# A change to a kernel

A Trainium2 kernel in raw Bass for eight cores. Each change is traced through the code before it is run; then its result is given, and at the end why.

## The inputs

From the reference program:

~~~python
kernel_name = 'mk_conv_preact_d2_conv_nchw2048_r2_bb03f7'
~~~

The reference program's inputs, by name, type and shape, before any split over the cores:

~~~text
x: float32 [4, 1024, 32, 32]
L0_conv_w_hw: float32 [32, 32, 1, 1]
L0_conv_b_hw: float32 [32]
L0_conv_gn_w: float32 [32]
L0_conv_gn_b: float32 [32]
L0_conv_w_b1: float32 [32, 32, 3, 3]
L0_conv_b_b1: float32 [32]
L0_conv_a_b1: float32 [1]
L0_conv_w_b2: float32 [32, 32, 3, 3]
L0_conv_b_b2: float32 [32]
L0_conv_a_b2: float32 [1]
L0_conv_w_cat: float32 [32, 64, 1, 1]
L0_conv_b_cat: float32 [32]
L1_conv_w_hw: float32 [32, 32, 1, 1]
L1_conv_b_hw: float32 [32]
L1_conv_gn_w: float32 [32]
L1_conv_gn_b: float32 [32]
L1_conv_w_b1: float32 [32, 32, 3, 3]
L1_conv_b_b1: float32 [32]
L1_conv_a_b1: float32 [1]
L1_conv_w_b2: float32 [32, 32, 3, 3]
L1_conv_b_b2: float32 [32]
L1_conv_a_b2: float32 [1]
L1_conv_w_cat: float32 [32, 64, 1, 1]
L1_conv_b_cat: float32 [32]
~~~

## The kernel

This version passes the check below. Parts that the changes do not touch are left out, as marked.

~~~python
from contextlib import ExitStack
import numpy as np
import concourse.bass as bass
from concourse import mybir
from concourse.alu_op_type import AluOpType as ALU
ACT = mybir.ActivationFunctionType
F32 = mybir.dt.float32
F16 = mybir.dt.float16
BF16 = mybir.dt.bfloat16
I32 = mybir.dt.int32
AX = mybir.AxisListType
CORES = 8
P = 128
B, CH, H, W = 4, 1024, 32, 32
CG = 32
G = P // CG
NPIX = H * W
TILES = B * CH // P // CORES
EPS = 1e-5
LAYERS = 2
LAST = LAYERS * TILES - 1
GX = 256
SHIFTS = (-1, 0, 1, 3)
PITCH = W + 2
# ... lines 25 to 30 left out
HALF = NPIX // 2
HROWS = H // 2
VEC = ("b_hw", "gn_w", "gn_b", "b_b1", "b_b2", "b_cat", "a_b1", "a_b2")
NV = len(VEC)
C_CONV = NV
C_HW = C_CONV + 2 * 3 * CG
C_CATN = C_HW + P
# ... lines 38 to 43 stand in the diff
        self.n = n
    def __add__(self, d):
# ... lines 46 to 76 left out
def half(stage, i):
    def on_half(n):
        stage(n, n.parts[i:i + 1])
    return on_half
def run_steps(prologue, order, epilogue):
    ahead = set()
    for stage, n in prologue:
        stage(Inst(n))
        ahead.add((stage, n))
    for n in range(LAST):
        for stage, offset in order:
            if Inst(n + offset).live and (stage, n + offset) not in ahead:
                stage(Inst(n + offset))
    for stage, offset in epilogue:
        stage(Inst(LAST + offset))
def build(nc, x_in, par_in, out):
    with ExitStack() as ctx:
        def sb(name, shape, dt=F32):
            return ctx.enter_context(nc.sbuf_tensor(name, shape, dt))
# ... lines 96 to 98 left out
        def sem(name):
            if name not in sems:
                sems[name] = ctx.enter_context(nc.semaphore(name))
            return sems[name]
# ... lines 103 to 111 stand in the diff
        whi = sb("whi", [P, LAYERS, 2, 3, CG], F16)
# ... lines 113 to 134 stand in the diff
        junk = [sb(f"junk{i}", [P, NPIX], BF16) for i in range(2)]
        xs = [sb(f"xs{i}", [P, 2 * H]) for i in range(4)]
        hwin = [sb(f"hwin{i}", [P, 2 * H]) for i in range(4)]
        thw = [sb(f"thw{i}", [P, 2 * H]) for i in range(4)]
        colp1 = [sb(f"colp1_{i}", [P, W]) for i in range(4)]
# ... lines 140 to 144 left out
        def sm(name, n, width=1):
            if name not in SM:
                SM[name] = (sum(w for _, w in SM.values()), width)
            at, w = SM[name]
            assert at + w <= 48
            return small[:, n.n % 4, at:at + w]
        keep = sb("keep", [P, TILES])
        mt = sb("mt", [P, TILES])
        zps = [psum(f"zps{k}", [P, NPIX]) for k in range(2)]
# ... lines 154 to 165 stand in the diff
            if n.live:
                eng.wait_ge(sem(name), n.done(per))
        def need_sums(eng, n):
            if n.layer == 0:
# ... lines 170 to 176 left out
        def need_first_blocks(eng, n):
            i, uses = n.n % REPS, n.n // REPS + 1
            eng.wait_ge(sem(f"rep{i}"), 16 * (uses * FIRST_BLOCKS - (POOL_COPIES if i == 0 else 0)))
            if n.n == 0:
                eng.wait_ge(sem("rep_pool"), 16 * POOL_COPIES)
        def need_last_block(eng, n):
            eng.wait_ge(sem(f"rep_last{n.n % REPS}"), 16 * (n.n // REPS + 1) * G)
        def x_of(n):
            return xin[n.tile] if n.layer == 0 else xmid[n.tile]
        FIRST_HALVES = [(f"load0_{i}", slice(i * HALF, (i + 1) * HALF)) for i in range(2)]
        def need_x(eng, n):
            if n.layer == 0:
                for name in (s for s, _ in FIRST_HALVES) if n.n == 0 else (f"load{n.tile}",):
                    eng.wait_ge(sem(name), 16)
            else:
                need(eng, "xnew", n.before)
# ... lines 193 to 200 stand in the diff
                r1 = min(H, H + shift)
                at = LEAD + (r0 - shift + 1) * PITCH
                size = (r1 - r0) * PITCH
                eng.dma_start(
# ... lines 205 to 212 left out
            sp.dma_start(par[:], par_in.rearrange("l p n -> p l n")).then_inc(sem("par"), 16)
# ... lines 214 to 228 left out
        def _(pool):
            g = nc.gpsimd
            chain = [0]
            def then(ins):
                chain[0] += 1
                ins.then_inc(sem("setup_pool"), 1)
                pool.wait_ge(sem("setup_pool"), chain[0])
            then(g.memset(ones_blk[:], 0.0))
            for i in range(G):
# ... lines 238 to 249 stand in the diff
            tail = LEAD + (SLOTS + 1 - max(SHIFTS) - 1) * PITCH
# ... lines 251 to 259 stand in the diff
                need(pool, "rs", n)
# ... lines 261 to 267 stand in the diff
                g.tensor_tensor(sm("hr", n), sm("rs", n, 2)[:, 0:1], nums[:, 4:5], ALU.mult).then_inc(sem("hr"), 1)
# ... lines 269 to 279 stand in the diff
                                ALU.mult).then_inc(sem("colp1"), 1)
                need(pool, "colp1", n)
                need(pool, "gate", n - 2)
                need(pool, "gx", n)
                cols = colp1[n.n % 4][:].unsqueeze(1).broadcast_to([P, H, W])
                g.tensor_tensor(img(gate1[n.parity][:]), img(gx[n.n % 4][:]), cols, ALU.mult).then_inc(sem("gate1"), 1)
            def gate_mean(n):
                need(pool, "gate", n)
                g.tensor_tensor(sm("negmu", n), sm("gsum", n), nums[:, 2:3], ALU.mult).then_inc(sem("negmu"), 1)
            def gate_rstd(n):
                need(pool, "sqg", n)
                g.tensor_tensor(sm("vg", n), sm("gsq", n), nums[:, 3:4], ALU.add).then_inc(sem("vg"), 1)
                need(pool, "vg", n)
# ... lines 293 to 300 stand in the diff
                need(pool, "cx", n)
                g.tensor_tensor(sm("gsumx", n), sm("cx", n), sm("rs", n, 2)[:, 0:1], ALU.mult).then_inc(sem("gsumx"), 1)
                if n.layer == 0:
                    g.tensor_scalar(keep[:, n.tile:n.tile + 1], sm("negm", n), -2.0 * GX, 0.0,
                                    ALU.mult, ALU.add).then_inc(sem("keep"), 1)
                else:
                    slot = slice(n.tile, n.tile + 1)
                    pool.wait_ge(sem("keep"), n.tile + 1)
                    g.tensor_scalar(mt[:, slot], keep[:, slot], sm("negm", n), 0.5 / GX,
                                    ALU.subtract, ALU.mult).then_inc(sem("mty"), 1)
                g.tensor_scalar(sm("q", n), sm("rs", n, 2)[:, 1:2], 2.0 * GX if n.layer == 0 else 1.0, 1.0,
                                ALU.mult, ALU.add).then_inc(sem("q"), 1)
                need(pool, "gsumx", n)
                if n.n == 0:
# ... lines 315 to 330 stand in the diff
            act.wait_ge(sem("blocks"), G)
            group_mean = 1.0 / (CG * NPIX)
            for blk, value in ((mean_blk, group_mean), (var_blk, group_mean / GX ** 2), (half_blk, 0.5)):
                a.activation(blk[:], ones_blk[:], ACT.Identity, scale=value).then_inc(sem("scaled_blocks"), 1)
            def softmax_gn_b(n):
# ... lines 336 to 352 stand in the diff
                need(act, "hw", n)
# ... lines 354 to 373 stand in the diff
                a.activation(junk[1][:], gate[n.parity][:], ACT.Square, bias=sm("negmu", n),
                             accum_out=sm("gsq", n)).then_inc(sem("sqg"), 1)
            def slope_conv(n, k, parts):
                need(act, f"pre{k + 1}", n - 1)
                la = n.layer
# ... lines 379 to 386 left out
            def exponent(n):
                need(act, "negmax", n)
                a.activation(sm("e", n), lrep[n.n % 4][:, 0:1], ACT.Exp, bias=sm("negmax", n)).then_inc(sem("exp"), 1)
                a.activation(eall[n.n % 4][:], lall[n.n % 4][:], ACT.Exp, bias=sm("negmax", n),
                             accum_out=sm("esum", n)).then_inc(sem("esum"), 1)
            def tanh_weights(n, parts=None):
                need(act, "kap", n)
# ... lines 394 to 400 stand in the diff
                    y = yout[n.tile]
# ... lines 402 to 415 stand in the diff
            v = nc.vector
            chain = [0]
            def then(ins):
                chain[0] += 1
                ins.then_inc(sem("setup_dve"), 1)
# ... lines 421 to 427 stand in the diff
                dve.wait_ge(sem("par"), 16)
                for la in range(LAYERS):
                    for k in range(2):
# ... lines 431 to 452 stand in the diff
                        at = C_CONV + k * 3 * CG
                        ins = v.tensor_scalar(wscaled[:, la, k, :], par[:, la, at:at + 3 * CG], col("scale", la, k), None,
                                              ALU.mult)
                then(ins)
                v.tensor_tensor(slope_b, bias, alpha, ALU.mult)
                whole = wscaled[:].rearrange("p l k x -> p (l k x)")
                hi, lo = (w[:].rearrange("p l k d o -> p (l k d o)") for w in (whi, wlo))
# ... lines 460 to 468 stand in the diff
                        at = C_CATT + k * P
# ... lines 470 to 480 stand in the diff
                    for i, (name, at) in enumerate(FIRST_HALVES):
                        dve.wait_ge(sem(name), 16)
                        ins = v.tensor_reduce(xs[0][:, i * HROWS:(i + 1) * HROWS], img(xin[0][:, at]), AX.X, ALU.add)
                else:
                    need_x(dve, n)
                    ins = v.tensor_reduce(xs[n.n % 4][:, 0:H], img(x_of(n)[:]), AX.X, ALU.add)
                ins.then_inc(sem("rows"), 1)
                if n.layer == 0:
                    need(dve, "rows", n)
                    v.tensor_reduce(sm("sx", n), xs[n.n % 4][:, 0:H], AX.X, ALU.add).then_inc(sem("sx"), 1)
            def column_sums(n):
                v.tensor_reduce(xs[n.n % 4][:, H:2 * H], x_of(n)[:].rearrange("p (h w) -> p w h", w=W), AX.X,
                                ALU.add).then_inc(sem("xs"), 1)
            def pivot(n):
# ... lines 495 to 509 stand in the diff
                v.tensor_scalar(sm("moved", n), sm("v2", n), NPIX / 4.0, sm("around", n), ALU.mult,
# ... lines 511 to 536 stand in the diff
                    dve.wait_ge(sem(f"slope{k + 1}"), count)
                    v.scalar_tensor_tensor(pre[k][:, at], zps[k][:, at], col("bias", n.layer, k), slope[k][:, at],
                                           ALU.add, ALU.max, accum_out=sums[:, i:i + 1]).then_inc(sem(f"pre{k + 1}"), 1)
            def prelu1(n):
                prelu(n, 0, n.whole)
            def prelu2(n, parts=None):
                prelu(n, 1, parts or n.parts)
            def branch_sums(n):
# ... lines 545 to 551 stand in the diff
                need(dve, "sqg", n - 2)
                rows = thw[n.n % 4][:, 0:H].unsqueeze(2).broadcast_to([P, H, W])
                v.scalar_tensor_tensor(img(gate[n.parity][:]), rows, 1.0, img(gate1[n.parity][:]), ALU.add, ALU.mult,
                                       accum_out=sm("gsum", n)).then_inc(sem("gate"), 1)
            def logits(n):
                need(dve, "mx2", n)
                v.tensor_scalar(lrep[n.n % 4][:], sps[:, LOGIT].broadcast_to([P, CG]), 1.0 / NPIX,
                                vec["b_cat"][n.layer], ALU.mult, ALU.add).then_inc(sem("logits"), 1)
# ... lines 560 to 562 left out
                v.tensor_reduce(sm("negmax", n), lall[n.n % 4][:], AX.X, ALU.max, negate=True).then_inc(sem("negmax"), 1)
            def softmax(n):
# ... lines 565 to 590 stand in the diff
                need(dve, "pre_c", n)
                need(dve, "gate", n)
                need(dve, "w", n - 1)
                v.scalar_tensor_tensor(wsum[:], gate[n.parity][:], sm("u", n), pre[1][:], ALU.mult,
# ... lines 595 to 601 stand in the diff
                    need(dve, "tanhw", n)
                    v.scalar_tensor_tensor(xmid[n.tile][:], wps[:], sm("q", n), gx[n.n % 4][:], ALU.add, ALU.mult,
                                           accum_out=sm("sx", n.after)).then_inc(sem("xnew"), 1)
                    return
                for count, at in parts or n.parts:
                    dve.wait_ge(sem("tanhw"), count)
# ... lines 608 to 624 stand in the diff
            t = nc.tensor
            def warm_up(n):
# ... lines 627 to 645 stand in the diff
                if half == 0 and d == 0:
                    if k == 0:
                        need_first_blocks(pe, n)
# ... lines 649 to 651 left out
                        pe.wait_ge(sem("weights"), 1)
# ... lines 653 to 664 left out
                if d == 2 and (half == 1 or k == 1 and len(n.parts) == 2):
                    ins.then_inc(sem(f"z{k + 1}"), 1)
            PARTS = [(k, half, d) for k in range(2) for half in range(2) for d in range(3)]
            def conv(first, last):
                def stage(n):
                    for part in PARTS[first:last]:
# ... lines 671 to 678 stand in the diff
                    ins = t.matmul(sps[:, LOGIT], cat_t[:, n.layer, k], sm("y", n, 2)[:, k:k + 1], start=(k == 0),
                                   stop=(k == 1 and n.n < LAST))
                if n.n == LAST:
                    pe.wait_ge(sem("pre2"), LAST + 2)
                    ins = t.matmul(sps[:, LOGIT], cat_t[:, n.layer, 1], sm("psum", n, 3)[:, 2:3], start=False, stop=True)
                ins.then_inc(sem("mx2"), 1)
            def mean_x(n):
# ... lines 686 to 730 stand in the diff
    out = np.zeros((P, NPAR), np.float32)
    for i, a in enumerate((b_hw, gn_w, gn_b, b_b1, b_b2, b_cat)):
        out[:, i] = np.tile(a, G)
# ... lines 734 to 741 left out
        rows = slice(g * CG, (g + 1) * CG)
# ... lines 743 to 764 left out
~~~

## The check

Each version is built for the chip and then run in the instruction-level simulator with its race detector on. The run must end, and the outputs must be finite and agree with the reference within bounds. A version can fail by a data race, a semaphore race, a deadlock, NaN or inf, wrong values, a read of memory that it has not written, or a refusal by the build. The simulator fills memory that was never written with NaN and refuses most reads of bytes that still belong to an earlier tile. The race detector takes semaphore waits and drains, with what follows from them, as order. Queue order serves between TensorE's matmuls and transposes, except in the row-tile case below; on another engine it does not order a compute instruction's write after an earlier compute instruction's read, whatever the distance. It also counts as data races, when nothing orders them, two engines on one PSUM bank and 32-partition quadrant, reads included; two matmuls from different row tiles of one tiling mode into one bank and quadrant; and two Pool instructions in which different Q7 cores both read or both write the same 16 partitions, the cores being counted from each operand's start partition. A wait on an engine's compute instruction covers its earlier compute instructions. Most reads of SBUF or PSUM bytes last written under another tensor's name are refused, padding included.

## Change 1, to the kernel above

~~~diff
--- before.py
+++ after.py
@@ -38,6 +38,7 @@
 C_CATT = C_CATN + 2 * P
 NPAR = C_CATT + 2 * P
 REPS = 3
+HLS = 3
 WARM_UP = 7
 class Inst:
     def __init__(self, n):
@@ -103,9 +104,11 @@
         par = sb("par", [P, LAYERS, NPAR])
         vec = {name: [par[:, la, i:i + 1] for la in range(LAYERS)] for i, name in enumerate(VEC)}
         pair = {name: sb(name, [P, LAYERS, 2])
-                for name in ("sign", "p2", "scale", "unscale", "bias", "slope_b", "v", "vs")}
+                for name in ("scale", "unscale", "bias", "slope_b", "v", "vs", "ratio")}
         single = {name: sb(name, [P, LAYERS])
-                  for name in ("negbmax", "e11", "x11", "k0", "half_b_hw", "gn_w_n", "v12")}
+                  for name in ("negbmax", "e11", "e11sum", "x11", "k0", "half_b_hw", "gn_w_n", "gn_w_v", "v12",
+                               "least_v", "size_v", "small_v", "v_base", "vs_base", "vs_base_r", "whole_v",
+                               "per_share", "half_tanh")}
         def col(name, la, k=None):
             return single[name][:, la:la + 1] if k is None else pair[name][:, la, k:k + 1]
         wscaled = sb("wscaled", [P, LAYERS, 2, 3 * CG])
@@ -113,22 +116,29 @@
         wlo = sb("wlo", [P, LAYERS, 2, 3, CG], F16)
         ones_blk = sb("ones_blk", [P, P])
         half_blk = sb("half_blk", [P, P])
+        ones_all = sb("ones_all", [P, P])
         mean_blk = sb("mean_blk", [P, P])
         var_blk = sb("var_blk", [P, P])
         nums = sb("nums", [P, 5])
         u_blk = sb("u_blk", [P, P])
+        v_blk = sb("v_blk", [P, LAYERS, P])
+        v12_blk = sb("v12_blk", [P, LAYERS, P])
+        v12_hi = sb("v12_hi", [P, LAYERS, P], F16)
+        v12_lo = sb("v12_lo", [P, LAYERS, P], F16)
         cat_t = sb("cat_t", [P, LAYERS, 2, P])
         wmax = sb("wmax", [P, LAYERS * 3])
-        wmaxr = sb("wmaxr", [P, LAYERS * 3])
+        p2 = sb("p2", [P, LAYERS * 3])
+        gnb_rep = sb("gnb_rep", [P, LAYERS, CG])
+        gnb_all = sb("gnb_all", [P, LAYERS, CG])
+        gnb_e = sb("gnb_e", [P, LAYERS, CG])
         xin = [sb(f"xin{i}", [P, NPIX]) for i in range(TILES)]
         xmid = [sb(f"xmid{i}", [P, NPIX]) for i in range(TILES)]
         yout = xin
         gx = [sb(f"gx{i}", [P, NPIX]) for i in range(4)]
-        hl = [sb(f"hl{i}", [P, 2, H * PITCH], F16) for i in range(2)]
+        hl = [sb(f"hl{i}", [P, 2, H * PITCH], F16) for i in range(HLS)]
         rep = [sb(f"rep{i}", [P, G, 2, PADDED], F16) for i in range(REPS)]
         gate1 = [sb(f"gate1_{i}", [P, NPIX]) for i in range(2)]
         gate = [sb(f"gate{i}", [P, NPIX]) for i in range(2)]
-        sgx = [sb(f"sgx{i}", [P, NPIX]) for i in range(2)]
         slope = [sb(f"slope{k}", [P, NPIX]) for k in range(2)]
         pre = [sb(f"pre{k}", [P, NPIX]) for k in range(2)]
         wsum = sb("wsum", [P, NPIX])
@@ -154,12 +164,11 @@
         wps = psum("wps", [P, NPIX])
         sps = psum("sps", [P, 512])
         hps = psum("hps", [P, 512])
-        LOGIT, KAPPA = slice(0, 1), slice(4, 6)
-        HW_OUT, MEAN, VAR = slice(0, 2 * H), slice(2 * H, 2 * H + 1), slice(2 * H + 1, 2 * H + 2)
+        LARGEST, SHARES = slice(0, 3 * LAYERS), slice(8, 8 + 2 * LAYERS)
+        LOGIT, KAPPA, HW_OUT = slice(0, 1), slice(4, 5), slice(16, 16 + 2 * H)
+        MEAN, VAR = slice(0, 1), slice(1, 2)
         def weights_bank(n):
             return zps[0] if n.n == LAST else wps
-        def stats_bank(n):
-            return wps if n.n == 1 else hps
         def img(ap):
             return ap.rearrange("p (h w) -> p h w", w=W)
         def need(eng, name, n, per=1):
@@ -193,8 +202,8 @@
         def replicate(eng, n, copies, landed=None):
             need(eng, "l", n)
             need(eng, "z2", n - REPS)
-            eng.wait_ge(sem("pads"), 2 + 2 * REPS)
-            src, dst = hl[n.parity], rep[n.n % REPS]
+            eng.wait_ge(sem("pads"), HLS + 2 * REPS)
+            src, dst = hl[n.n % HLS], rep[n.n % REPS]
             for g, s in (COPIES[i] for i in copies):
                 shift = SHIFTS[s]
                 r0 = max(0, shift - 1)
@@ -238,12 +247,13 @@
                 at = slice(i * CG, (i + 1) * CG)
                 g.memset(ones_blk[at, at], 1.0).then_inc(sem("blocks"), 1)
             pool.wait_ge(sem("blocks"), G)
+            g.memset(ones_all[:], 1.0).then_inc(sem("ones_all"), 1)
             g.memset(nums[:, 0:1], -0.5)
             g.memset(nums[:, 1:2], 0.5)
             g.memset(nums[:, 2:3], -1.0 / NPIX)
             g.memset(nums[:, 3:4], (4 * GX) ** 2 * EPS * NPIX)
             then(g.memset(nums[:, 4:5], 0.5 / GX))
-            for i in range(2):
+            for i in range(HLS):
                 rows = hl[i][:].rearrange("p e (h w) -> p (e h) w", w=PITCH)
                 g.memset(rows[:, :, W:PITCH], 0.0).then_inc(sem("pads"), 1)
             head = LEAD + (1 - min(SHIFTS)) * PITCH
@@ -251,9 +261,6 @@
             for i in range(REPS):
                 g.memset(rep[i][:, :, :, 0:head], 0.0).then_inc(sem("pads"), 1)
                 g.memset(rep[i][:, :, :, tail:PADDED], 0.0).then_inc(sem("pads"), 1)
-            def setup_largest(n):
-                pool.wait_ge(sem("wmax"), 2 * LAYERS + 1)
-                g.partition_all_reduce(wmaxr[:], wmax[:], P, bass.bass_isa.ReduceOp.max).then_inc(sem("wmaxr"), 1)
             def deviation(n):
                 need(pool, "veps", n)
                 g.tensor_tensor(sm("rs", n, 2), sm("veps", n, 2), nums[:, 0:2], ALU.pow).then_inc(sem("rs"), 1)
@@ -261,7 +268,6 @@
                 g.tensor_tensor(sm("nmr", n), sm("negm", n), sm("rs", n, 2)[:, 0:1], ALU.mult).then_inc(sem("nmr"), 1)
             def normalise(n):
                 need(pool, "xnew", n - 4)
-                need(pool, "sgx", n - 4)
                 g.tensor_scalar(gx[n.n % 4][:], x_of(n)[:], sm("negm", n), sm("rs", n, 2)[:, 0:1],
                                 ALU.add, ALU.mult).then_inc(sem("gx"), 1)
             def half_scale(n):
@@ -269,11 +275,16 @@
             def low(n):
                 need(pool, "gx", n)
                 need(pool, "h", n)
-                dst = hl[n.parity][:, :, :].rearrange("p e (h w) -> p e h w", w=PITCH)
+                dst = hl[n.n % HLS][:, :, :].rearrange("p e (h w) -> p e h w", w=PITCH)
                 g.tensor_tensor(dst[:, 1, :, 0:W], img(gx[n.n % 4][:]), dst[:, 0, :, 0:W],
                                 ALU.subtract).then_inc(sem("l"), 1)
             def replicate_share(n):
                 replicate(pool, n, POOL_SHARE, "rep_pool")
+            def gate_input(n):
+                need(pool, "negm", n)
+                need(pool, "xs", n)
+                g.tensor_scalar(hwin[n.n % 4][:], xs[n.n % 4][:], 1.0 / W, sm("negm", n),
+                                ALU.mult, ALU.add).then_inc(sem("hwin"), 1)
             def gate_columns(n):
                 need(pool, "thw", n)
                 g.tensor_scalar(colp1[n.n % 4][:], thw[n.n % 4][:, H:2 * H], 1.0, 1.0, ALU.add,
@@ -293,8 +304,13 @@
                 g.tensor_tensor(sm("rg", n), sm("vg", n), nums[:, 0:1], ALU.pow).then_inc(sem("rg"), 1)
                 need(pool, "rg", n)
                 if n.n == 0:
-                    pool.wait_ge(sem("scaled_vec"), 2)
+                    pool.wait_ge(sem("consts"), 1)
+                g.tensor_tensor(sm("rwv", n), sm("rg", n), col("gn_w_v", n.layer), ALU.mult).then_inc(sem("rwv"), 1)
                 g.tensor_tensor(sm("rw", n), sm("rg", n), col("gn_w_n", n.layer), ALU.mult).then_inc(sem("rw"), 1)
+                need(pool, "rw", n)
+                need(pool, "negmu", n)
+                g.tensor_scalar(sm("shift", n), sm("rw", n), sm("negmu", n), vec["gn_b"][n.layer],
+                                ALU.mult, ALU.add).then_inc(sem("shift"), 1)
             def totals(n):
                 g.tensor_scalar(sm("cx", n), sm("negm", n), float(NPIX), sm("sx", n),
                                 ALU.mult, ALU.add).then_inc(sem("cx"), 1)
@@ -315,16 +331,12 @@
                     pool.wait_ge(sem("weights"), 1)
                 scales = pair["scale"][:, n.layer]
                 g.tensor_tensor(sm("gs", n, 2), scales, sm("gsumx", n).broadcast_to([P, 2]), ALU.mult).then_inc(sem("gs"), 1)
-            def sum_first(n):
-                need(pool, "sgx", n)
-                need(pool, "spre1", n)
-                g.tensor_tensor(pre[0][:], pre[0][:], sgx[n.parity][:], ALU.add).then_inc(sem("pre_b"), 1)
-            run_steps([(deviation, 0), (normalise, 0), (setup_largest, 0), (replicate_share, 0),
-                       (deviation, 1), (normalise, 1), (half_scale, 0), (gate_columns, 0), (gate_mean, 0),
-                       (half_scale, 1), (totals, 0)],
-                      [(sum_first, -1), (gate_columns, 1), (deviation, 2), (totals, 1), (normalise, 2),
-                       (low, 2), (gate_rstd, 0), (gate_mean, 1), (half_scale, 2)],
-                      [(sum_first, -1), (gate_rstd, 0), (sum_first, 0)])
+            run_steps([(deviation, 0), (normalise, 0), (half_scale, 0), (replicate_share, 0),
+                       (deviation, 1), (normalise, 1), (half_scale, 1), (gate_input, 0), (gate_columns, 0),
+                       (totals, 0), (gate_input, 1)],
+                      [(gate_mean, 0), (deviation, 2), (half_scale, 2), (gate_rstd, 0), (totals, 1), (normalise, 2),
+                       (low, 2), (gate_columns, 1), (gate_input, 2)],
+                      [(gate_mean, 0), (gate_rstd, 0)])
         @block.scalar
         def _(act):
             a = nc.scalar
@@ -336,17 +348,25 @@
                 act.wait_ge(sem("negbmax"), 1)
                 for la in range(LAYERS):
                     a.activation(col("e11", la), vec["gn_b"][la], ACT.Exp, bias=col("negbmax", la)).then_inc(sem("e11"), 1)
+                    a.activation(gnb_e[:, la], gnb_all[:, la], ACT.Exp, bias=col("negbmax", la),
+                                 accum_out=col("e11sum", la)).then_inc(sem("e11"), 1)
             def square_x(n):
                 need_x(act, n)
                 need(act, "sqx", n - 1)
-                a.activation(junk[0][:], x_of(n)[:], ACT.Square, bias=x_of(n)[:, 0:1], scale=-1.0,
-                             accum_out=sm("xsq", n)).then_inc(sem("sqx"), 1)
+                if n.n < 2:
+                    a.activation(junk[0][:], x_of(n)[:], ACT.Square, bias=x_of(n)[:, 0:1], scale=-1.0,
+                                 accum_out=sm("xsq", n)).then_inc(sem("sqx"), 1)
+                    return
+                need(act, "negm", n)
+                a.activation(junk[0][:], x_of(n)[:], ACT.Square, bias=sm("negm", n),
+                             accum_out=sm("ssq", n)).then_inc(sem("sqx"), 1)
             def high(n):
                 need(act, "nmr", n)
-                if (n - 2).live:
-                    need_first_blocks(act, n - 2)
-                    need_last_block(act, n - 2)
-                dst = hl[n.parity][:, :, :].rearrange("p e (h w) -> p e h w", w=PITCH)
+                if (n - HLS).live:
+                    need_first_blocks(act, n - HLS)
+                    need_last_block(act, n - HLS)
+                need(act, "wgx", n - HLS)
+                dst = hl[n.n % HLS][:, :, :].rearrange("p e (h w) -> p e h w", w=PITCH)
                 a.activation(dst[:, 0, :, 0:W], img(x_of(n)[:]), ACT.Identity, bias=sm("nmr", n),
                              scale=sm("rs", n, 2)[:, 0:1]).then_inc(sem("h"), 1)
             def gates(n):
@@ -354,20 +374,8 @@
                 need(act, "hr", n)
                 if n.n == 0:
                     act.wait_ge(sem("scaled_vec"), 1)
-                a.activation(thw[n.n % 4][:], stats_bank(n)[:, HW_OUT], ACT.Tanh, bias=col("half_b_hw", n.layer),
+                a.activation(thw[n.n % 4][:], sps[:, HW_OUT], ACT.Tanh, bias=col("half_b_hw", n.layer),
                              scale=sm("hr", n)).then_inc(sem("thw"), 1)
-            def scaled_gx(n):
-                need(act, "gx", n)
-                if n.n == 0:
-                    act.wait_ge(sem("consts"), 1)
-                need(act, "pre_b", n - 2)
-                a.activation(sgx[n.parity][:], gx[n.n % 4][:], ACT.Identity,
-                             scale=col("v12", n.layer)).then_inc(sem("sgx"), 1)
-            def scaled_first(n):
-                need(act, "pre1", n)
-                if n.n == 0:
-                    act.wait_ge(sem("consts"), 1)
-                a.activation(pre[0][:], pre[0][:], ACT.Identity, scale=col("vs", n.layer, 0)).then_inc(sem("spre1"), 1)
             def square_gate(n):
                 need(act, "negmu", n)
                 need(act, "sqg", n - 1)
@@ -394,7 +402,8 @@
                 for count, at in parts or n.parts:
                     act.wait_ge(sem("w"), count)
                     w = weights_bank(n)[:, at]
-                    a.activation(w, w, ACT.Tanh, bias=sm("kap", n), scale=0.5).then_inc(sem("tanhw"), 1)
+                    a.activation(w, w, ACT.Tanh, bias=sm("kap", n),
+                                 scale=col("half_tanh", n.layer)).then_inc(sem("tanhw"), 1)
             def final(n, parts=None):
                 if n.layer == 1:
                     act.wait_ge(sem("mty"), n.tile + 1)
@@ -402,14 +411,12 @@
                     for count, at in parts or n.parts:
                         act.wait_ge(sem("xnew"), count)
                         a.activation(y[:, at], y[:, at], ACT.Identity, bias=mt[:, n.tile:n.tile + 1], scale=0.5 / GX).then_inc(sem("fin"), 1)
-            run_steps([(square_x, 0), (high, 0), (square_x, 1), (softmax_gn_b, 0), (high, 1), (gates, 0),
-                       (gates, 1)],
+            run_steps([(square_x, 0), (high, 0), (square_x, 1), (softmax_gn_b, 0), (high, 1), (gates, 0)],
                       [(slope2, -1), (square_x, 2), (gates, 1), (square_gate, 0), (exponent, -1),
-                       (scaled_gx, 0), (slope1, 0), (final, -2), (high, 2), (tanh_weights, -1),
-                       (scaled_first, 0)],
-                      [(slope2, -1), (scaled_gx, 0), (exponent, -1), (slope1, 0), (square_gate, 0),
-                       (scaled_first, 0), (half(slope2, 0), 0), (half(slope2, 1), 0), (final, -2),
-                       (tanh_weights, -1), (exponent, 0), (final, -1), (half(tanh_weights, 0), 0),
+                       (slope1, 0), (high, 2), (tanh_weights, -1), (final, -1)],
+                      [(slope2, -1), (square_gate, 0), (exponent, -1), (slope1, 0), (tanh_weights, -1),
+                       (half(slope2, 0), 0), (half(slope2, 1), 0), (final, -1),
+                       (exponent, 0), (half(tanh_weights, 0), 0),
                        (half(tanh_weights, 1), 0), (half(final, 0), 0), (half(final, 1), 0)])
         @block.vector
         def _(dve):
@@ -421,7 +428,7 @@
                 dve.wait_ge(sem("setup_dve"), chain[0])
             i_bias, i_alpha = VEC.index("b_b1"), VEC.index("a_b1")
             b_conv, alpha = par[:, :, i_bias:i_bias + 2], par[:, :, i_alpha:i_alpha + 2]
-            sign, p2, scale, unscale, bias, slope_b, v_cat, vs = (pair[name][:] for name in pair)
+            scale, unscale, bias, slope_b, v_cat, vs, ratio = (pair[name][:] for name in pair)
             def vec_of(name):
                 return par[:, :, VEC.index(name)]
             def setup_largest(n):
@@ -431,22 +438,24 @@
                         at = C_CONV + k * 3 * CG
                         v.tensor_reduce(wmax[:, 2 * la + k:2 * la + k + 1], par[:, la, at:at + 3 * CG], AX.X, ALU.max,
                                         apply_absolute_value=True).then_inc(sem("wmax"), 1)
-                v.tensor_copy(wmax[:, 2 * LAYERS:3 * LAYERS], vec_of("gn_b")).then_inc(sem("wmax"), 1)
-                then(v.tensor_scalar(sign, alpha, 1.0, 2.0, ALU.is_le, ALU.mult))
+                    v.tensor_reduce(wmax[:, 2 * LAYERS + la:2 * LAYERS + la + 1], par[:, la, C_CATN:C_CATN + 2 * P], AX.X,
+                                    ALU.max, apply_absolute_value=True).then_inc(sem("wmax"), 1)
+                then(v.tensor_copy(gnb_rep[:], vec_of("gn_b").unsqueeze(2).broadcast_to([P, LAYERS, CG])))
+                for la in range(LAYERS):
+                    ins = v.transpose(gnb_all[:, la], gnb_rep[:, la])
+                then(ins)
+                v.tensor_reduce(single["negbmax"][:], gnb_all[:], AX.X, ALU.max, negate=True).then_inc(sem("negbmax"), 1)
                 v.tensor_scalar(single["half_b_hw"][:], vec_of("b_hw"), 0.5, None, ALU.mult).then_inc(sem("scaled_vec"), 1)
                 v.tensor_scalar(single["gn_w_n"][:], vec_of("gn_w"), float(NPIX) ** 0.5, None,
                                 ALU.mult).then_inc(sem("scaled_vec"), 1)
-                then(v.tensor_scalar(sign, sign, -1.0, None, ALU.add))
             def setup_weights(n):
-                dve.wait_ge(sem("wmaxr"), 1)
-                v.tensor_scalar(single["negbmax"][:], wmaxr[:, 2 * LAYERS:3 * LAYERS], -1.0, None,
-                                ALU.mult).then_inc(sem("negbmax"), 1)
-                largest = wmaxr[:, 0:2 * LAYERS].rearrange("p (l k) -> p l k", k=2)
-                then(v.tensor_scalar(p2, largest, 2.0 ** -100, None, ALU.max))
-                then(v.tensor_scalar(p2.bitcast(I32), p2.bitcast(I32), 0x7F800000, None, ALU.bitwise_and))
-                v.scalar_tensor_tensor(unscale, p2, 2.0 ** -14 / GX, sign, ALU.mult, ALU.mult)
-                then(v.reciprocal(scale, p2))
-                then(v.scalar_tensor_tensor(scale, scale, 2.0 ** 14, sign, ALU.mult, ALU.mult))
+                dve.wait_ge(sem("largest"), 1)
+                then(v.tensor_scalar(p2[:], sps[:, LARGEST], 2.0 ** -20, None, ALU.max))
+                then(v.tensor_scalar(p2[:].bitcast(I32), p2[:].bitcast(I32), 0x7F800000, None, ALU.bitwise_and))
+                p2_conv = p2[:, 0:2 * LAYERS].rearrange("p (l k) -> p l k", k=2)
+                v.tensor_scalar(unscale, p2_conv, 2.0 ** -14 / GX, None, ALU.mult)
+                then(v.reciprocal(scale, p2_conv))
+                then(v.tensor_scalar(scale, scale, 2.0 ** 14, None, ALU.mult))
                 v.scalar_tensor_tensor(bias, b_conv, float(GX), scale, ALU.mult, ALU.mult)
                 for la in range(LAYERS):
                     for k in range(2):
@@ -460,9 +469,8 @@
                 then(v.tensor_copy(hi, whole))
                 v.tensor_tensor(lo, whole, hi, ALU.subtract).then_inc(sem("weights"), 1)
             def setup_shares(n):
-                dve.wait_ge(sem("e11sum"), 1)
-                then(v.reciprocal(single["x11"][:], sps[:, 0:LAYERS]))
-                dve.wait_ge(sem("e11"), LAYERS)
+                dve.wait_ge(sem("e11"), 2 * LAYERS)
+                then(v.reciprocal(single["x11"][:], single["e11sum"][:]))
                 v.tensor_tensor(single["x11"][:], single["x11"][:], single["e11"][:], ALU.mult).then_inc(sem("x11"), 1)
                 for la in range(LAYERS):
                     for k in range(2):
@@ -470,11 +478,35 @@
                         v.tensor_scalar(cat_t[:, la, k], par[:, la, at:at + P], col("unscale", la, k), None, ALU.mult)
                 dve.wait_ge(sem("x11"), 1)
                 v.tensor_tensor(single["k0"][:], single["x11"][:], vec_of("b_cat"), ALU.mult)
+            def setup_consts(n):
+                p2_cat = p2[:, 2 * LAYERS:3 * LAYERS]
+                least, size, small_v, base, vs_base, vs_base_r, whole_v, per_share = (
+                    single[name][:] for name in ("least_v", "size_v", "small_v", "v_base", "vs_base", "vs_base_r",
+                                                 "whole_v", "per_share"))
                 dve.wait_ge(sem("v12"), 1)
-                then(v.tensor_copy(v_cat, sps[:, 0:2 * LAYERS].rearrange("p (l k) -> p l k", k=2)))
-                then(v.tensor_tensor(single["v12"][:], v_cat[:, :, 0], v_cat[:, :, 1], ALU.add))
-                v.tensor_scalar(single["v12"][:], single["v12"][:], 1.0 / GX, None, ALU.mult)
-                v.tensor_tensor(vs, v_cat, unscale, ALU.mult).then_inc(sem("consts"), 1)
+                v.tensor_scalar(least, p2_cat, 2.0 ** -44, None, ALU.mult)
+                v.reciprocal(per_share, p2_cat)
+                v.tensor_scalar(single["half_tanh"][:], p2_cat, 2.0 ** -14 / GX, None, ALU.mult)
+                then(v.tensor_copy(v_cat, sps[:, SHARES].rearrange("p (l k) -> p l k", k=2)))
+                v.tensor_scalar(per_share, per_share, 2.0 ** 13, None, ALU.mult)
+                v.scalar_tensor_tensor(size, v_cat[:, :, 0], -1.0, v_cat[:, :, 0], ALU.mult, ALU.max)
+                v.tensor_tensor(vs, v_cat, unscale, ALU.mult)
+                then(v.tensor_tensor(whole_v, v_cat[:, :, 0], v_cat[:, :, 1], ALU.add))
+                v.tensor_tensor(single["v12"][:], whole_v, per_share, ALU.mult)
+                then(v.tensor_tensor(small_v, size, least, ALU.is_lt))
+                then(v.scalar_tensor_tensor(small_v, small_v, 2.0, least, ALU.mult, ALU.mult))
+                then(v.tensor_tensor(base, v_cat[:, :, 0], small_v, ALU.add))
+                then(v.tensor_tensor(vs_base, base, unscale[:, :, 0], ALU.mult))
+                then(v.reciprocal(vs_base_r, vs_base))
+                v.scalar_tensor_tensor(base, vs_base, float(GX), per_share, ALU.mult, ALU.mult)
+                v.tensor_tensor(single["gn_w_v"][:], single["gn_w_n"][:], vs_base_r, ALU.mult)
+                then(v.tensor_tensor(ratio[:, :, 1], vs[:, :, 1], vs_base_r, ALU.mult))
+                for la in range(LAYERS):
+                    v.tensor_scalar(v_blk[:, la], ones_blk[:], col("v_base", la), None, ALU.mult)
+                    ins = v.tensor_scalar(v12_blk[:, la], ones_blk[:], col("v12", la), None, ALU.mult)
+                then(ins)
+                then(v.tensor_copy(v12_hi[:], v12_blk[:]))
+                v.tensor_tensor(v12_lo[:], v12_blk[:], v12_hi[:], ALU.subtract).then_inc(sem("consts"), 1)
                 dve.wait_ge(sem("consts"), 1)
             def row_sums(n):
                 if n.n == 0:
@@ -495,15 +527,17 @@
                 need_sums(dve, n)
                 first = x_of(n)[:, 0:1]
                 v.tensor_scalar(sm("twice", n), first, 2.0, None, ALU.mult).then_inc(sem("twice"), 1)
-                v.scalar_tensor_tensor(sm("around", n), first, -float(NPIX), sm("sx", n), ALU.mult,
-                                       ALU.add).then_inc(sem("around"), 1)
-            def moments(n):
+                v.tensor_scalar(sm("around", n), first, -float(NPIX), sm("sx", n), ALU.mult,
+                                ALU.add).then_inc(sem("around"), 1)
+            def mean(n):
                 need(dve, "m", n)
                 need(dve, "gs", n - 4)
                 need(dve, "q", n - 4)
-                v.tensor_scalar(sm("negm", n), stats_bank(n)[:, MEAN], -1.0, None, ALU.mult).then_inc(sem("negm"), 1)
+                v.tensor_scalar(sm("negm", n), hps[:, MEAN], -1.0, None, ALU.mult).then_inc(sem("negm"), 1)
+            def moments(n):
+                mean(n)
                 need(dve, "twice", n)
-                v.tensor_scalar(sm("v2", n), stats_bank(n)[:, MEAN], -2.0, sm("twice", n), ALU.mult,
+                v.tensor_scalar(sm("v2", n), hps[:, MEAN], -2.0, sm("twice", n), ALU.mult,
                                 ALU.add).then_inc(sem("v2"), 1)
                 need(dve, "v2", n)
                 need(dve, "around", n)
@@ -511,26 +545,21 @@
                                 ALU.add).then_inc(sem("moved"), 1)
                 need(dve, "moved", n)
                 need(dve, "sqx", n)
-                v.scalar_tensor_tensor(sm("ssq", n), sm("moved", n), sm("v2", n), sm("xsq", n), ALU.mult,
-                                       ALU.add).then_inc(sem("ssq"), 1)
+                v.tensor_scalar(sm("ssq", n), sm("moved", n), sm("v2", n), sm("xsq", n), ALU.mult,
+                                ALU.add).then_inc(sem("ssq"), 1)
             def variance(n):
                 need(dve, "var", n)
                 eps = EPS / GX ** 2 if n.layer == 0 else 4 * EPS
-                v.tensor_scalar(sm("veps", n, 2), stats_bank(n)[:, VAR].broadcast_to([P, 2]), eps, None,
+                v.tensor_scalar(sm("veps", n, 2), hps[:, VAR].broadcast_to([P, 2]), eps, None,
                                 ALU.add).then_inc(sem("veps"), 1)
-            def gate_input(n):
-                need(dve, "negm", n)
-                need(dve, "xs", n)
-                v.tensor_scalar(hwin[n.n % 4][:], xs[n.n % 4][:], 1.0 / W, sm("negm", n),
-                                ALU.mult, ALU.add).then_inc(sem("hwin"), 1)
             def low(n):
                 need(dve, "gx", n)
                 need(dve, "h", n)
-                dst = hl[n.parity][:, :, :].rearrange("p e (h w) -> p e h w", w=PITCH)
+                dst = hl[n.n % HLS][:, :, :].rearrange("p e (h w) -> p e h w", w=PITCH)
                 v.tensor_tensor(dst[:, 1, :, 0:W], img(gx[n.n % 4][:]), dst[:, 0, :, 0:W],
                                 ALU.subtract).then_inc(sem("l"), 1)
             def prelu(n, k, parts):
-                need(dve, "pre_c" if k == 0 else "wsum", n - 1)
+                need(dve, "wsum" if k == 1 else "pre_c", n - 1)
                 sums = sm("psum", n, 3)
                 for count, at in parts:
                     i = k + count - n.done()
@@ -545,7 +574,9 @@
                 need(dve, "gs", n)
                 need(dve, "pre1", n)
                 need(dve, "pre2", n)
-                v.tensor_tensor(sm("y", n, 2), sm("psum", n, 3)[:, 0:2], sm("gs", n, 2), ALU.add).then_inc(sem("y"), 1)
+                for k in range(2):
+                    v.tensor_scalar(sm("y", n, 2)[:, k:k + 1], sm("psum", n, 3)[:, k:k + 1], sm("gs", n, 2)[:, k:k + 1],
+                                    None, ALU.add).then_inc(sem("y"), 1)
             def gate_rows(n):
                 need(dve, "gate1", n)
                 need(dve, "wsum", n - 2)
@@ -565,26 +596,24 @@
                 need(dve, "esum", n)
                 v.reciprocal(sm("rsum", n), sm("esum", n)).then_inc(sem("rsum"), 1)
                 need(dve, "rsum", n)
-                need(dve, "rw", n)
-                v.scalar_tensor_tensor(sm("u", n), sm("rsum", n), sm("rw", n), sm("e", n), ALU.mult,
-                                       ALU.mult).then_inc(sem("u"), 1)
+                need(dve, "rwv", n)
+                v.tensor_scalar(sm("u", n), sm("rsum", n), sm("rwv", n), sm("e", n), ALU.mult,
+                                ALU.mult).then_inc(sem("u"), 1)
             def constant_terms(n):
-                la = n.layer
                 need(dve, "rsum", n)
-                v.tensor_tensor(sm("x21", n), sm("e", n), sm("rsum", n), ALU.mult).then_inc(sem("x21"), 1)
-                need(dve, "u", n)
-                v.tensor_tensor(sm("c", n, 2)[:, 1:2], sm("u", n), sm("negmu", n), ALU.mult).then_inc(sem("c"), 1)
+                v.tensor_scalar(sm("x21", n), sm("e", n), sm("rsum", n), None, ALU.mult).then_inc(sem("x21"), 1)
+                need(dve, "shift", n)
                 need(dve, "x21", n)
-                v.tensor_scalar(sm("c", n, 2)[:, 0:1], sm("x21", n), vec["gn_b"][la], col("k0", la),
+                v.tensor_scalar(sm("c", n), sm("x21", n), sm("shift", n), col("k0", n.layer),
                                 ALU.mult, ALU.add).then_inc(sem("c"), 1)
             def gate_weights(n):
                 need(dve, "u", n)
-                v.tensor_scalar(u_blk[:], ones_blk[:], sm("u", n), None, ALU.mult).then_inc(sem("u_blk"), 1)
+                v.tensor_scalar(u_blk[:], v_blk[:, n.layer], sm("u", n), None, ALU.mult).then_inc(sem("u_blk"), 1)
             def sum_second(n, parts=None):
-                need(dve, "pre_b", n)
+                need(dve, "pre1", n)
                 for count, at in parts or n.parts:
                     dve.wait_ge(sem("pre2"), count)
-                    v.scalar_tensor_tensor(pre[1][:, at], pre[1][:, at], col("vs", n.layer, 1), pre[0][:, at], ALU.mult,
+                    v.scalar_tensor_tensor(pre[1][:, at], pre[1][:, at], col("ratio", n.layer, 1), pre[0][:, at], ALU.mult,
                                            ALU.add).then_inc(sem("pre_c"), 1)
             def sum_gate(n):
                 need(dve, "u", n)
@@ -595,7 +624,7 @@
                                        ALU.add).then_inc(sem("wsum"), 1)
             def kappa(n):
                 need(dve, "kappa", n)
-                v.tensor_reduce(sm("kap", n), sps[:, KAPPA], AX.X, ALU.add).then_inc(sem("kap"), 1)
+                v.tensor_copy(sm("kap", n), sps[:, KAPPA]).then_inc(sem("kap"), 1)
             def update(n, parts=None):
                 need(dve, "q", n)
                 if n.layer == 0:
@@ -608,17 +637,16 @@
                     v.scalar_tensor_tensor(yout[n.tile][:, at], weights_bank(n)[:, at], sm("q", n), gx[n.n % 4][:, at], ALU.add,
                                            ALU.mult).then_inc(sem("xnew"), 1)
             run_steps([(row_sums, 0), (pivot, 0), (moments, 0), (variance, 0), (setup_largest, 0),
-                       (row_sums, 1), (low, 0), (pivot, 1), (moments, 1), (setup_weights, 0), (variance, 1),
-                       (column_sums, 0), (column_sums, 1), (gate_input, 0), (gate_input, 1), (low, 1),
-                       (setup_shares, 0), (gate_rows, 0)],
-                      [(row_sums, 2), (prelu2, -1), (branch_sums, -1), (pivot, 2), (moments, 2), (logits, -1),
-                       (sum_second, -1), (variance, 2), (softmax, -1), (sum_gate, -1), (column_sums, 2),
-                       (constant_terms, -1), (gate_rows, 1), (kappa, -1), (prelu1, 0), (gate_input, 2),
-                       (update, -1)],
-                      [(prelu2, -1), (branch_sums, -1), (logits, -1), (sum_second, -1), (softmax, -1),
-                       (sum_gate, -1), (prelu1, 0), (constant_terms, -1), (half(prelu2, 0), 0), (kappa, -1),
-                       (branch_sums, 0), (half(prelu2, 1), 0), (half(sum_second, 0), 0), (logits, 0),
-                       (half(sum_second, 1), 0), (softmax, 0), (gate_weights, 0), (update, -1),
+                       (low, 0), (row_sums, 1), (pivot, 1), (moments, 1), (setup_weights, 0), (variance, 1),
+                       (column_sums, 0), (low, 1), (setup_shares, 0), (column_sums, 1), (row_sums, 2),
+                       (setup_consts, 0)],
+                      [(gate_rows, 0), (mean, 2), (prelu2, -1), (branch_sums, -1), (sum_second, -1), (logits, -1),
+                       (variance, 2), (softmax, -1), (sum_gate, -1), (constant_terms, -1), (prelu1, 0),
+                       (column_sums, 2), (kappa, -1), (update, -1), (row_sums, 3)],
+                      [(gate_rows, 0), (prelu2, -1), (branch_sums, -1), (sum_second, -1), (logits, -1),
+                       (softmax, -1), (sum_gate, -1), (constant_terms, -1), (prelu1, 0), (kappa, -1), (update, -1),
+                       (half(prelu2, 0), 0), (branch_sums, 0), (half(prelu2, 1), 0), (half(sum_second, 0), 0),
+                       (logits, 0), (half(sum_second, 1), 0), (softmax, 0), (gate_weights, 0),
                        (constant_terms, 0), (kappa, 0), (half(update, 0), 0), (half(update, 1), 0)])
         @block.tensor
         def _(pe):
@@ -627,19 +655,16 @@
                 pe.wait_ge(sem("blocks"), G)
                 for _ in range(WARM_UP):
                     t.matmul(zps[0][:, 0:P], ones_blk[:], ones_blk[:], start=True, stop=True)
-            def setup_softmax(n):
-                pe.wait_ge(sem("blocks"), G)
-                pe.wait_ge(sem("e11"), LAYERS)
-                t.matmul(sps[:, 0:LAYERS], ones_blk[:], single["e11"][:], start=True, stop=True).then_inc(sem("e11sum"), 1)
+            def setup_largest(n):
+                pe.wait_ge(sem("ones_all"), 1)
+                pe.wait_ge(sem("wmax"), 3 * LAYERS)
+                t.matmul(sps[:, LARGEST], ones_all[:], wmax[:], start=True, stop=True).then_inc(sem("largest"), 1)
             def setup_shares(n):
-                if n.n > 0:
-                    return
                 pe.wait_ge(sem("x11"), 1)
                 for la in range(LAYERS):
                     for k in range(2):
-                        at = C_CATN + k * P
-                        ins = t.matmul(sps[:, 2 * la + k:2 * la + k + 1], par[:, la, at:at + P], col("x11", la),
-                                       start=True, stop=True)
+                        at, to = C_CATN + k * P, SHARES.start + 2 * la + k
+                        ins = t.matmul(sps[:, to:to + 1], par[:, la, at:at + P], col("x11", la), start=True, stop=True)
                 ins.then_inc(sem("v12"), 1)
             def conv_part(n, k, half, d):
                 la = n.layer
@@ -671,8 +696,9 @@
                         conv_part(n, *part)
                 return stage
             def mean_x2(n):
-                need(pe, "y", n)
+                need(pe, "y", n, 2)
                 need(pe, "kap", n - 1)
+                need(pe, "thw", n + 2 if (n + 2).live else n + 1 if (n + 1).live else n)
                 if n.n == 0:
                     pe.wait_ge(sem("consts"), 1)
                 for k in range(2):
@@ -686,45 +712,56 @@
                 need_sums(pe, n)
                 if n.n == 0:
                     pe.wait_ge(sem("scaled_blocks"), 2)
-                if n.n > 1:
-                    need(pe, "thw", n - 1)
-                t.matmul(stats_bank(n)[:, MEAN], mean_blk[:], sm("sx", n), start=True, stop=True).then_inc(sem("m"), 1)
+                need(pe, "veps", n - 1)
+                t.matmul(hps[:, MEAN], mean_blk[:], sm("sx", n), start=True, stop=True).then_inc(sem("m"), 1)
             def var_x(n):
-                need(pe, "ssq", n)
-                t.matmul(stats_bank(n)[:, VAR], var_blk[:], sm("ssq", n), start=True, stop=True).then_inc(sem("var"), 1)
+                need(pe, "ssq" if n.n < 2 else "sqx", n)
+                t.matmul(hps[:, VAR], var_blk[:], sm("ssq", n), start=True, stop=True).then_inc(sem("var"), 1)
             def hw_gates(n):
                 need(pe, "hwin", n)
-                need(pe, "veps", n)
-                t.matmul(stats_bank(n)[:, HW_OUT], par[:, n.layer, C_HW:C_HW + P], hwin[n.n % 4][:],
+                need(pe, "thw", n - 1)
+                need(pe, "kap", n - 3)
+                t.matmul(sps[:, HW_OUT], par[:, n.layer, C_HW:C_HW + P], hwin[n.n % 4][:],
                          start=True, stop=True).then_inc(sem("hw"), 1)
             def constants(n):
                 if n.n == 0:
                     pe.wait_ge(sem("scaled_blocks"), 3)
-                need(pe, "c", n, 2)
+                need(pe, "c", n)
                 need(pe, "logits", n)
-                t.matmul(sps[:, KAPPA], half_blk[:], sm("c", n, 2), start=True, stop=True).then_inc(sem("kappa"), 1)
+                t.matmul(sps[:, KAPPA], half_blk[:], sm("c", n), start=True, stop=True).then_inc(sem("kappa"), 1)
+            def weights_gx(n):
+                if n.n == 0:
+                    pe.wait_ge(sem("consts"), 1)
+                need(pe, "pre1" if n.n == LAST else "xnew", n if n.n == LAST else n - 1)
+                passes = ((0, v12_hi), (0, v12_lo), (1, v12_hi))
+                for half in range(2):
+                    at = slice(half * HALF, (half + 1) * HALF)
+                    for p, (part, w) in enumerate(passes):
+                        rows = hl[n.n % HLS][:, part].rearrange("p (h w) -> p h w", w=PITCH)
+                        ins = t.matmul(weights_bank(n)[:, at], w[:, n.layer],
+                                       rows[:, half * HROWS:(half + 1) * HROWS, 0:W], start=(p == 0), stop=False)
+                ins.then_inc(sem("wgx"), 1)
             def weights(n):
                 need(pe, "wsum", n)
-                need(pe, "xnew", n - 1)
                 for half in range(2):
                     at = slice(half * HALF, (half + 1) * HALF)
-                    ins = t.matmul(wps[:, at], ones_blk[:], wsum[:, at], start=True, stop=True)
+                    ins = t.matmul(wps[:, at], v_blk[:, n.layer], wsum[:, at], start=False, stop=True)
                 ins.then_inc(sem("w"), 1)
             def last_convs(n, parts=None):
-                need(pe, "pre1", n)
                 for count, at in parts or n.parts:
                     pe.wait_ge(sem("pre_c"), count)
-                    t.matmul(weights_bank(n)[:, at], ones_blk[:], pre[1][:, at], start=True, stop=False)
+                    t.matmul(weights_bank(n)[:, at], v_blk[:, n.layer], pre[1][:, at], start=False, stop=False)
             def last_weights(n, parts=None):
                 pe.wait_ge(sem("u_blk"), 1)
                 for _, at in parts or n.parts:
                     t.matmul(weights_bank(n)[:, at], u_blk[:], gate[n.parity][:, at], start=False, stop=True).then_inc(sem("w"), 1)
-            run_steps([(mean_x, 0), (var_x, 0), (mean_x, 1), (setup_softmax, 0), (var_x, 1), (warm_up, 0),
-                       (hw_gates, 0), (hw_gates, 1), (warm_up, 1)],
-                      [(setup_shares, 0), (conv(0, 4), 0), (mean_x, 2), (mean_x2, -1), (conv(4, 5), 0),
-                       (var_x, 2), (conv(5, 9), 0), (weights, -1), (constants, -1), (conv(9, 12), 0),
-                       (hw_gates, 2)],
-                      [(conv(0, 4), 0), (mean_x2, -1), (conv(4, 12), 0), (constants, -1), (weights, -1),
+            run_steps([(mean_x, 0), (var_x, 0), (setup_largest, 0), (mean_x, 1), (warm_up, 0), (var_x, 1),
+                       (hw_gates, 0), (warm_up, 1), (setup_shares, 0)],
+                      [(conv(0, 1), 0), (hw_gates, 1), (mean_x, 2), (conv(1, 4), 0), (mean_x2, -1), (conv(4, 5), 0),
+                       (var_x, 2), (conv(5, 6), 0), (weights_gx, -1), (constants, -1), (weights, -1),
+                       (conv(6, 12), 0)],
+                      [(conv(0, 4), 0), (mean_x2, -1), (conv(4, 6), 0), (weights_gx, -1), (constants, -1),
+                       (weights, -1), (conv(6, 12), 0), (weights_gx, 0),
                        (mean_x2, 0), (half(last_convs, 0), 0), (half(last_convs, 1), 0),
                        (half(last_weights, 0), 0), (constants, 0), (half(last_weights, 1), 0)])
 def pack(w_hw, b_hw, gn_w, gn_b, w_b1, b_b1, a_b1, w_b2, b_b2, a_b2, w_cat, b_cat):
~~~

### Trace

1. Hunks in diff order.
   - Constants: `HLS = 3`.
   - Setup tensors: `ratio`, `e11sum`, `gn_w_v` and others are added, `sign` goes, and `p2` becomes [P, 6].
   - New `ones_all`, `v_blk`, `v12_hi/lo`, `gnb_*`; `hl` has three slots; `sgx` is gone.
   - PSUM: `LARGEST` is `sps` columns 0:6, `SHARES` 8:12, `KAPPA` 4:5, and `HW_OUT` 16:80 (now in `sps`). `MEAN` and `VAR` are columns 0 and 1 of `hps`.
   - `replicate`: pads wait, slot by `HLS`.
   - Pool: all-reduce and `sum_first` removed, `gate_input` moved in, `rwv` and `shift` added, steps reordered.
   - ACT: group exponentials, two forms of `square_x`, a `wgx` wait in `high`, `gates` from `sps`, `scaled_*` removed.
   - DVE: largest, weights, shares, new `setup_consts`, `mean`, operand forms, steps.
   - PE: `setup_largest`, `setup_shares` to `SHARES`, `hw_gates` to `sps`, `weights_gx`, `weights` with `start=False`, steps.

2. Pads: the `hl` loop now increments 3 times and the `rep` loop 6 times. The wait is `HLS + 2 * REPS` = 9. The counts match.

3. Softmax sum: `gnb_rep` holds each partition's value 32 times. `v.transpose` works in 32x32 blocks, so each partition of `gnb_all` gets its quadrant's 32 values. The `then` calls wait between these steps. `e11` rises by 2 per layer, and DVE waits for 4. `e11sum` is written before it is read. `negbmax` is incremented by the reduce after the transposes. This closes.

4. `wmax`: 2 increments per layer plus 1 per layer give 6, and PE waits for `3 * LAYERS` = 6. Columns 0..3 and 4..5 are all written. `ones_all` gives a sum over the partitions. It bounds the maximum and is used as a power-of-two scale, so it is legal as a value.

5. Reads of `LARGEST` against PE's next write of `sps`. DVE `setup_weights` reads `sps[:, LARGEST]`. PE's next writer of that bank is `hw_gates(0)`, which has `need(pe, "hwin", n)`. `hwin(0)` comes from Pool after `need(pool, "xs", n)`, and `xs(0)` comes from DVE `column_sums(0)`, listed after `setup_weights`. A wait on an engine's compute instruction covers its earlier compute instructions, so this pair is ordered.

6. Does the next PE write wait for the reader of `HW_OUT`? The PE prologue ends with `(hw_gates, 0), (warm_up, 1), (setup_shares, 0)`. ACT `gates(0)` reads `sps[:, HW_OUT]`, columns 16:80 on all partitions, and increments `thw`. PE `setup_shares` writes `sps` columns 8..11, the same 2 KiB bank and the same quadrants, after only `pe.wait_ge(sem("x11"), 1)`. `warm_up` waits on `blocks` and writes `zps[0]`.

7. What does `x11` carry? It is incremented in DVE `setup_shares` after `dve.wait_ge(sem("e11"), 2 * LAYERS)`.
   - ACT's order is `softmax_gn_b`, `high(1)`, `gates(0)`, so `e11` precedes `gates(0)`.
   - DVE's earlier `low(1)` waits for `h(1)`, which is also before `gates(0)`.
   - It also waits for `gx(1)`. Pool issues `normalise(1)` before `gate_input(0)` and `gate_columns(0)`, and the latter is the first Pool stage to wait on `thw(0)`.
   - `m(1)` and `var(1)` come from PE instructions before `hw_gates(0)`.

   No printed wait reaches `thw(0)`. The matmuls of `setup_shares` and the read in `gates(0)` are therefore unordered. The Trainium skill's PSUM page says that TensorE writing and ScalarE reading one bank and quadrant collide even at different columns. The check counts this as a data race.

8. The same question for `hw_gates(1)` and DVE's read of `SHARES`. DVE's prologue ends `column_sums(1)`, `row_sums(2)`, `setup_consts`, and the last one does `v.tensor_copy(v_cat, sps[:, SHARES]...)`. PE after `setup_shares` runs `conv(0, 1)` and then `hw_gates(1)`.
   - `hw_gates(1)` waits for `hwin(1)` and `thw(0)`; `kap(-2)` is not live.
   - `hwin(1)` needs `xs(1)`, given by `column_sums(1)`, which is before the copy.
   - Pool stages ahead of `gate_input(1)` wait for `l(0)`, `pads`, `xs(0)`, `thw(0)`, `colp1(0)`, `gx`, `weights` and statistics of tiles 0 and 1; none of these is `consts`.
   - The conv part waits for copies and `weights`; a few lines of it are left out.
   - The first printed wait of PE on `consts` is in `weights_gx(0)` or `mean_x2(0)`, one trip later.

   This is a second unordered pair on the `sps` bank, as far as the printed lines show.

9. Steady state of `sps`. In trip n=1, `hw_gates(2)` waits for `thw(1)`. `mean_x2(0)` waits for `thw(2)`, so the logit matmuls follow the ACT read. In trip n=3, `hw_gates(4)` waits for `kap(1)`, and `logits(1)` was before it. DVE's logits and kappa reads are thus closed. At the end, `mean_x2(7)` waits for `thw(7)`.

10. `hps`: `mean_x(n)` waits for `veps(n-1)`, whose DVE instruction follows the `MEAN` reads. `var_x` waits for `ssq` from DVE for tiles 0 and 1. From tile 2 it waits for `sqx`, which ACT issues after `negm`. DVE's `negm` read is over by then. This is ordered.

11. `hl` reuse: in trip 1, `high(3)` overwrites slot 0. It waits for both replication groups of tile 0 and for `wgx(0)`. PE's `weights_gx(0)` runs in trip 1 after `var_x(3)`, which waits for `sqx(3)`. ACT issues `square_x(3)` before `high(3)`, so no cycle forms.

12. `weights_gx` opens each bank of `wps` with `start=(p == 0)` after `xnew(n-1)`, and `weights` adds with `start=False`. For tile 7 the target is `zps[0]`. `pre1(7)` follows `slope1` and the DVE reads. The accumulation order is right.

13. `mean(2)` on DVE waits for `m(2)`, after PE's `hw_gates(1)`. That needs `xs(1)` and `thw(0)`, both already issued. ACT's `gates(1)` follows `square_x(2)`, which needs `negm(2)`; the chain runs forward. No deadlock shows in the first trips. The full SBUF total cannot be formed from the printed lines.

14. Weighing: the pair of step 7 is unordered on every schedule and comes first, during setup. The pair of step 8 stands behind it. Values, counts and slot reuse hold elsewhere. The forecast is a data race on the `sps` bank, between PE's `setup_shares` and ACT's `gates(0)`. The remaining doubt is whether the detector reports a pair that touches disjoint columns when their times lie apart.

Verdict before the run: it fails with a data race (chance of passing: 14 in 100).

### Result

The version failed with a data race.

~~~text
PsumBankConflict: PSUM bank conflict (core 0): PE WRITE(sps) and the earlier Activation READ(sps) both use PSUM bank 6, partitions 0-31, and nothing orders them: the earlier instruction is Activation instruction #12 and engine PE is only synchronized with Activation instructions through #11.
Prior Instruction I-571 : ACT Activation wait:S[scaled_vec]>=1 out=[dt.float32@thw0_set:[[64, 128], [1, 64]]] in=[dt.float32@sps_set+16:[[512, 128], [1, 64]], dt.float32@half_b_hw_set:[[2, 128], [1, 1]], dt.float32@small_set+6:[[192, 128], [1, 1]], 0] func=ActivationFunctionType.Tanh  update:S[thw]++1
Current Instruction I-1352 :  PE Matmult wait:S[x11]>=1 out=[dt.float32@sps_set+8:[[512, 128], [1, 1]]] in=[dt.float32@x11_set:[[2, 128], [1, 1]], dt.float32@par_set+328:[[1680, 128], [1, 128]]] start_tensor_calc=True stop_tensor_calc=True tile_size=(128, 128) tile_position=(0, 0) 
~~~

## Trying a fix

Steps 6 and 7 found this fault: I-1352 is the first matmul of PE `setup_shares`, writing `sps` column 8 behind only `x11`; I-571 is `gates(0)` reading columns 16:80. It needs `thw(0)`. Step 8's pair, `hw_gates(1)` against the `v_cat` copy, needs `consts`.

~~~diff
--- before.py
+++ after.py
@@ -662,4 +662,5 @@
             def setup_shares(n):
                 pe.wait_ge(sem("x11"), 1)
+                need(pe, "thw", n)
                 for la in range(LAYERS):
                     for k in range(2):
@@ -722,4 +723,6 @@
                 need(pe, "thw", n - 1)
                 need(pe, "kap", n - 3)
+                if n.n == 1:
+                    pe.wait_ge(sem("consts"), 1)
                 t.matmul(sps[:, HW_OUT], par[:, n.layer, C_HW:C_HW + P], hwin[n.n % 4][:],
                          start=True, stop=True).then_inc(sem("hw"), 1)
~~~

`thw(0)` ends the ACT read before the share matmuls, and `consts` ends the DVE copy before `hw_gates(1)`. Neither wait closes a cycle: `gates(0)` needs `hw(0)`, issued earlier, and DVE reaches `setup_consts` with no need of `hw(1)` or `m(2)`. No count or space changes. A later race, a value error or a fault in left-out lines may still have been hidden, since the run stopped during setup. Chance of passing: 81 in 100.

The patched version passed the check.

The pass confirms that with both waits nothing else fails, in setup or later; the patched version was not run on a chip. The patch cures the fault. The `consts` wait was not tested alone. PE now holds the share matmuls until `gates(0)` has ended, and holds `hw_gates(1)` with `conv(1, 4)` behind it until `setup_consts` ends. The first wait could also stand in DVE's `setup_shares`, ahead of `x11`.

## Why change 1 failed

The rule is in the stated check and in the Trainium skill's PSUM page: two engines on one bank and quadrant need order, even at disjoint columns.

Before the change, `HW_OUT` lay in `stats_bank(n)`, which is `hps` or `wps`, while the shares used `sps`. No wait between the two was needed.

On a chip (not run) overlap is possible: the page measured `PSUM_COLLISION`, status 1004, and wrong data for colliding reads.

The trace in hindsight. Steps 6 and 7 decided it: they give the pair, the `x11` wait and `high(1)` as the last ordered ACT instruction, and both hold.

Recounted: pads 3 + 6 = 9, `wmax` 3 * 2 = 6, `e11` 4, `LAST` 7.

The doubt in step 14 about disjoint columns is settled: the detector reports them.

The failing run stopped at the first pair, so no run tested step 8's second pair. That pair rests partly on left-out lines of the conv part. The patched version orders it with a wait on `consts` in `hw_gates(1)`, whatever those lines hold. Step 13 left the SBUF total open; the build went through. Its finding of no deadlock holds with the two added waits as well.

To carry over. When a change moves a PSUM region into a bank that other code also uses, setup code included, list every engine's access to that bank and find, for each cross-engine pair that shares a quadrant, a wait or drain that orders the later access after the earlier one, be it a read or a write. Disjoint columns and the order of stages on one queue do not supply it.
